# A change to a kernel

A Trainium2 kernel in Tile. Each change is traced through the code before it is run; then its result is given, and at the end why.

## The inputs

From the reference program:

~~~python
kernel_name = 'mk_seq_postln_d1_jaxref_r8_3449e5'
~~~

The reference program's inputs, by name, type and shape:

~~~text
L0_attn_x: float32 [2, 1024, 256]
L0_attn_Wq: float32 [256, 256]
L0_attn_Wk: float32 [256, 64]
L0_attn_Wv: float32 [256, 64]
L0_attn_Wo: float32 [256, 256]
L0_ffn_router_w: float32 [8, 256]
L0_ffn_gate_up_proj: float32 [8, 256, 1024]
L0_ffn_down_proj: float32 [8, 512, 256]
L0_ffn_shared_gate_w: float32 [256, 512]
L0_ffn_shared_up_w: float32 [256, 512]
L0_ffn_shared_down_w: float32 [512, 256]
~~~

## The kernel

This version passes the check below. Parts that the changes do not touch are left out, as marked.

~~~python
from contextlib import ExitStack
import concourse.bass as bass
import concourse.tile as tile
from concourse import mybir
from concourse.bass import ts
from concourse.masks import make_identity
from concourse._compat import with_exitstack
F32 = mybir.dt.float32
I32 = mybir.dt.int32
AF = mybir.ActivationFunctionType
ALU = mybir.AluOpType
AX = mybir.AxisListType
PSUM = bass.MemoryType.PSUM
P = 128
N_HEAD = 16
N_KV = 4
REP = N_HEAD // N_KV
HD = 16
PAD = 32
ROW_POS = 0
ROW_MAX = 1
ROW_HEAD = 16
EPS = 1e-5
MASKED = -3.0e38
def alibi_slopes():
    start = 2.0 ** (-(2.0 ** (-(4 - 3))))
    return [start * start**i for i in range(N_KV)]
@with_exitstack
def attn_moe_postln_kernel(
# ... lines 30 to 43 left out
):
    nc = tc.nc
    B, T, C = x.shape
    E, _, F2 = gate_up.shape
    FF = F2 // 2
    KC = C // P
    FC = FF // P
    QT = T // P
    NTT = B * QT
    TB = 512
    TPB = TB // P
    HALF = N_KV // 2
    NS = NTT + E - 1
    ROW = C + 4
# ... lines 58 to 60 left out
    const = ctx.enter_context(tc.tile_pool(name="const", bufs=1))
    stat = ctx.enter_context(tc.tile_pool(name="stat", bufs=4))
    attn_scope = ExitStack()
    acon = attn_scope.enter_context(tc.tile_pool(name="acon", bufs=1))
    xs = const.tile([P, NTT, C], F32, tag="xs", name="xs")
    wq_raw = acon.tile([P, KC, C], F32, tag="wq_raw", name="wq_raw")
    wk_raw = acon.tile([P, KC, N_KV * HD], F32, tag="wk_raw", name="wk_raw")
    wv_sb = acon.tile([P, KC, N_KV * HD], F32, tag="wv", name="wv_sb")
    wo_sb = acon.tile([P, KC, C], F32, tag="wo", name="wo_sb")
    rw_raw = acon.tile([E, C], F32, tag="rw_raw", name="rw_raw")
# ... lines 71 to 78 left out
    sh_gu = const.tile([P, KC, F2], F32, tag="sh_gu", name="sh_gu")
    sh_d = const.tile([P, FC, C], F32, tag="sh_d", name="sh_d")
# ... lines 81 to 83 left out
    ident = const.tile([P, P], F32, tag="ident", name="ident")
    make_identity(nc, ident)
    neg_half = const.tile([P, 1], F32, tag="neg_half", name="neg_half")
    nc.gpsimd.memset(neg_half, -0.5)
    wq_pad = acon.tile([P, KC, REP, N_KV, PAD], F32, tag="wq_pad", name="wq_pad")
    wk_pad = acon.tile([P, KC, N_KV, PAD], F32, tag="wk_pad", name="wk_pad")
# ... lines 90 to 104 left out
    rowsel = acon.tile([P, 2], F32, tag="rowsel", name="rowsel")
    qbias = acon.tile([P, 1], F32, tag="qbias", name="qbias")
    slopes = acon.tile([P, N_KV], F32, tag="slopes", name="slopes")
# ... lines 108 to 114 left out
    kaug = acon.tile([P, T], F32, tag="kaug", name="kaug")
    nc.gpsimd.iota(
        kaug, [[1, T]], base=0, channel_multiplier=0, allow_small_or_imprecise_dtypes=True
    )
    nc.vector.tensor_scalar(kaug, kaug, rowsel[:, 0:1], rowsel[:, 1:2], ALU.mult, ALU.add)
    mnegs = []
    for i in range(2):
        m = acon.tile([P, REP, N_KV, PAD], F32, tag=f"mneg{i}", name=f"mneg{i}")
        nc.gpsimd.memset(m, 0.0)
        mnegs.append(m)
    vs = []
    for b in range(B):
        v = acon.tile([P, QT, N_KV, PAD], F32, tag=f"v{b}", name=f"v_{b}")
# ... lines 128 to 130 left out
    iota_e = const.tile([P, E], F32, tag="iota_e", name="iota_e")
# ... lines 132 to 134 left out
    x1T = const.tile([P, KC, NTT * P], F32, tag="x1T", name="x1T")
    rwT = acon.tile([P, KC, E], F32, tag="rwT", name="rwT")
    logits = const.tile([P, NTT, E], F32, tag="logits", name="logits")
    slot_x = tc.dram_tile([NS * P, ROW], F32, name="slot_x")
    slot_z = tc.dram_tile([NS * P, C], F32, name="slot_z")
    empty = acon.tile([P, ROW], F32, tag="empty", name="empty")
# ... lines 141 to 150 left out
    def layernorm(t):
        st = stat.tile([P, nc.vector.BN_STATS_DIM], F32, tag="bn", name="bn")
        mv = stat.tile([P, nc.vector.BN_AGGR_DIM], F32, tag="mv", name="mv")
        rstd = stat.tile([P, 1], F32, tag="rstd", name="rstd")
        nc.vector.bn_stats(st, t)
        nc.vector.bn_aggr(mv, st)
        nc.vector.tensor_scalar_add(rstd, mv[:, 1:2], EPS)
        nc.gpsimd.tensor_tensor(rstd, rstd, neg_half, ALU.pow)
        nc.vector.tensor_scalar(t, t, mv[:, 0:1], rstd, ALU.subtract, ALU.mult)
    with (
        tc.tile_pool(name="xT", bufs=1) as xTp,
        tc.tile_pool(name="qk", bufs=2) as qkp,
        tc.tile_pool(name="probT", bufs=4) as ptp,
        tc.tile_pool(name="rowmax", bufs=2) as mp,
        tc.tile_pool(name="y", bufs=2) as yp,
        tc.tile_pool(name="ps_st", bufs=3, space=PSUM) as ps_st,
        tc.tile_pool(name="ps_y", bufs=1, space=PSUM) as ps_y,
        tc.tile_pool(name="ps_m", bufs=1, space=PSUM) as ps_m,
        tc.manual_schedule(engines={mybir.EngineType.PE}),
    ):
        rps = ps_m.tile([P, KC, E], F32, tag="m", name="rps")
        for c in range(KC):
            nc.tensor.transpose(rps[:, c, :], rw_raw[:, ts(c, P)], ident[:E, :E])
        nc.vector.tensor_copy(rwT, rps)
        qT, kT, xT = {}, {}, {}
        def do_xT(b, i):
            if i == 0:
                xT[b] = xTp.tile([P, KC, T], F32, tag="xT", name=f"xT_{b}")
            for c in range(KC):
                tp = ps_m.tile([P, 4, P], F32, tag="m", name="xtp")
                for j in range(4):
                    nc.tensor.transpose(tp[:, j, :], xs[:, b * QT + i + j, ts(c, P)], ident)
                nc.scalar.copy(xT[b][:, c, i * P : (i + 4) * P], tp.rearrange("p a b -> p (a b)"))
                yield
        def project(dst, b, w, i):
            for c in range(KC):
                nc.tensor.matmul(
                    dst,
                    lhsT=w(c),
                    rhs=xT[b][:, c, i : i + 512],
                    start=(c == 0),
                    stop=(c == KC - 1),
                )
        def do_k(b, i):
            if i == 0:
                kT[b] = qkp.tile([P, T], F32, tag="kT", name=f"kT_{b}")
                qT[b] = qkp.tile([P, REP, T], F32, tag="qT", name=f"qT_{b}")
            pj = ps_m.tile([P, 512], F32, tag="m", name="kpj")
            project(pj, b, lambda c: wk_pad[:, c].rearrange("p g d -> p (g d)"), i)
            nc.vector.tensor_add(kT[b][:, i : i + 512], pj, kaug[:, i : i + 512])
            yield
        def do_q(b, i, wide):
            if wide:
                for r in range(0, REP, 2):
                    pj = ps_st.tile([P, 2, 512], F32, tag="st", name="qpj")
                    for j in range(2):
                        project(
                            pj[:, j],
                            b,
                            lambda c, r=r + j: wq_pad[:, c, r].rearrange("p g d -> p (g d)"),
                            i,
                        )
                    nc.scalar.activation(
                        qT[b][:, r : r + 2, i : i + 512], pj, AF.Identity, bias=qbias
                    )
                    yield
            else:
                for r in range(REP):
                    pj = ps_m.tile([P, 512], F32, tag="m", name="qpj")
                    project(
                        pj, b, lambda c, r=r: wq_pad[:, c, r].rearrange("p g d -> p (g d)"), i
                    )
                    nc.scalar.activation(
                        qT[b][:, r, i : i + 512], pj, AF.Identity, bias=qbias
                    )
                    yield
        def do_v(b, i):
            pv = ps_m.tile([P, 4, N_KV, HD], F32, tag="m", name="pv")
            for j in range(4):
                for c in range(KC):
                    nc.tensor.matmul(
                        pv[:, j].rearrange("p g d -> p (g d)"),
                        lhsT=xT[b][:, c, ts(i + j, P)],
                        rhs=wv_sb[:, c, :],
                        start=(c == 0),
                        stop=(c == KC - 1),
                    )
            nc.vector.tensor_copy(vs[b][:, i : i + 4, :, 0:HD], pv)
            yield
        def projections(b, i, wide=False):
            yield from do_xT(b, i)
            yield from do_k(b, i * P)
            yield from do_q(b, i * P, wide)
            yield from do_v(b, i)
        def s_units(b, qt):
            units = [(0, REP, qt, 1)]
            done = 0
            while done < qt:
                n = 4 if qt - done >= 4 else 2 if qt - done >= 2 else 1
                units += [(r, 4 // n, done, n) for r in range(0, REP, 4 // n)]
                done += n
            return [(b, qt, k, *u) for k, u in enumerate(units)]
        rowmax, parts = {}, {}
        def start_s(unit, h):
            b, qt, k, r0, nr, key, n = unit
            if k == 0 and (b, qt) not in rowmax:
                rowmax[b, qt] = (
                    mp.tile([P, N_KV, REP, P], F32, tag="diag", name="diag"),
                    mp.tile([P, N_KV, REP, 4], F32, tag="past", name="past"),
                )
                parts[b, qt] = {qt: 0}
            parts[b, qt].setdefault(key, len(parts[b, qt]))
            sp = ps_st.tile([P, HALF, 512], F32, tag="st", name="s_ps")
            mms = []
            for r in range(nr):
                for j in range(HALF):
                    rows = slice((h * HALF + j) * PAD, (h * HALF + j + 1) * PAD)
                    mms.append(
                        lambda r=r, j=j, rows=rows: nc.tensor.matmul(
                            sp[:, j, r * n * P : (r + 1) * n * P],
                            lhsT=qT[b][rows, r0 + r, ts(qt, P)],
                            rhs=kT[b][rows, key * P : (key + n) * P],
                            start=True,
                            stop=True,
                        )
                    )
            return sp, mms
        def end_s(unit, h, sp, last):
            b, qt, k, r0, nr, key, n = unit
            diag, past = rowmax[b, qt]
            gs = slice(h * HALF, (h + 1) * HALF)
            if k:
                nc.vector.tensor_reduce(
                    past[:, gs, r0 : r0 + nr, parts[b, qt][key]],
                    sp.rearrange("p j (r k) -> p j r k", r=nr),
                    AX.X,
                    ALU.max,
                    negate=True,
                )
            else:
                nc.scalar.copy(diag[:, gs].rearrange("p g r k -> p g (r k)"), sp)
                if last:
                    nc.gpsimd.affine_select(
                        out=diag,
                        in_=diag,
                        pattern=[[0, REP * N_KV], [-1, P]],
                        compare_op=ALU.is_ge,
                        fill=MASKED,
                        base=0,
                        channel_multiplier=1,
                    )
                    nc.vector.tensor_reduce(
                        past[:, :, :, 0], diag, AX.X, ALU.max, negate=True
                    )
        qS = {}
        def spread_maxima(b, qt):
            past = rowmax.pop((b, qt))[1]
            mneg = mnegs[qt % 2]
            nc.vector.tensor_reduce(
                mneg[:, :, :, ROW_MAX].rearrange("p r g -> p g r"),
                past[:, :, :, : len(parts[b, qt])],
                AX.X,
                ALU.min,
            )
            mT = ps_m.tile([P, REP, P], F32, tag="m", name="mT")
            for r in range(REP):
                nc.tensor.transpose(mT[:, r, :], mneg[:, r].rearrange("p g d -> p (g d)"), ident)
            q = mp.tile([P, REP, P], F32, tag="qS", name="qS")
            nc.vector.tensor_add(q, qT[b][:, :, ts(qt, P)], mT)
            qS[b, qt] = q
        probs, yTs = {}, {}
        def start_t(b, qt, kt, h):
            tp = ps_st.tile([P, HALF, 512], F32, tag="st", name="t_ps")
            mms = []
            for j in range(HALF):
                rows = slice((h * HALF + j) * PAD, (h * HALF + j + 1) * PAD)
                mms.append(
                    lambda j=j, rows=rows: nc.tensor.matmul(
                        tp[:, j, :],
                        lhsT=kT[b][rows, ts(kt, P)],
                        rhs=qS[b, qt][rows].rearrange("p r q -> p (r q)"),
                        start=True,
                        stop=True,
                    )
                )
            return tp, mms
        def end_t(b, qt, kt, h, tp):
            if (b, qt, kt) not in probs:
                if kt == qt:
                    p = ptp.tile([P, N_KV, 512], F32, tag="pD", name="pD", bufs=2)
                else:
                    p = ptp.tile([P, N_KV, 512], F32, tag="pT", name="pT")
                probs[b, qt, kt] = p
            p = probs[b, qt, kt][:, h * HALF : (h + 1) * HALF, :]
            if kt == qt:
                nc.scalar.copy(p, tp)
                nc.gpsimd.affine_select(
                    out=p,
                    in_=p,
                    pattern=[[0, HALF * REP], [1, P]],
                    compare_op=ALU.is_ge,
                    fill=MASKED,
                    base=0,
                    channel_multiplier=-1,
                )
                nc.scalar.activation(p, p, AF.Exp)
            else:
                nc.scalar.activation(p, tp, AF.Exp)
        def product(b, qt, kt, start, stop):
            p = probs.pop((b, qt, kt))
            if start:
                yTs[b, qt] = ps_y.tile([P, 512], F32, tag="y", name="yT")
            for g in range(N_KV):
                nc.tensor.matmul(
                    yTs[b, qt][g * PAD : (g + 1) * PAD],
                    lhsT=vs[b][:, kt, g, :],
                    rhs=p[:, g, :],
                    start=start,
                    stop=stop,
                )
        def finish(b, qt):
            tt = b * QT + qt
            y_raw = yp.tile([P, REP, P], F32, tag="y_raw", name="y_raw")
            y_n = yp.tile([P, N_KV, REP, HD], F32, tag="y_n", name="y_n")
            y_nT = yp.tile([P, KC, P], F32, tag="y_nT", name="y_nT")
            nc.scalar.copy(y_raw.rearrange("p r q -> p (r q)"), yTs.pop((b, qt)))
            yield
            yq = ps_m.tile([P, REP, N_KV, PAD], F32, tag="m", name="yq")
            for r in range(REP):
                nc.tensor.transpose(yq[:, r].rearrange("p g d -> p (g d)"), y_raw[:, r, :], ident)
            rs = stat.tile([P, REP, N_KV], F32, tag="rs", name="rs")
            nc.vector.reciprocal(rs, yq[:, :, :, HD])
            nc.vector.tensor_mul(
                y_n.rearrange("p g r d -> p r g d"),
                yq[:, :, :, 0:HD],
                rs.unsqueeze(3).broadcast_to([P, REP, N_KV, HD]),
            )
            yield
            tp = ps_m.tile([P, KC, P], F32, tag="m", name="ytp")
            for c in range(KC):
                nc.tensor.transpose(
                    tp[:, c, :], y_n.rearrange("p g r d -> p (g r d)")[:, ts(c, P)], ident
                )
            nc.scalar.copy(y_nT, tp)
            yield
            o_ps = ps_m.tile([P, C], F32, tag="m", name="o_ps")
            for c in range(KC):
                nc.tensor.matmul(
                    o_ps, lhsT=y_nT[:, c, :], rhs=wo_sb[:, c, :], start=(c == 0), stop=(c == KC - 1)
                )
            nc.vector.tensor_add(xs[:, tt, :], xs[:, tt, :], o_ps)
            layernorm(xs[:, tt, :])
            yield
            yield
            tp = ps_m.tile([P, KC, P], F32, tag="m", name="x1tp")
            for c in range(KC):
                nc.tensor.transpose(tp[:, c, :], xs[:, tt, ts(c, P)], ident)
            nc.scalar.copy(x1T[:, :, ts(tt, P)], tp)
            yield
            lg = ps_m.tile([P, E], F32, tag="m", name="lg")
            for c in range(KC):
                nc.tensor.matmul(
                    lg,
                    lhsT=x1T[:, c, ts(tt, P)],
                    rhs=rwT[:, c, :],
                    start=(c == 0),
                    stop=(c == KC - 1),
                )
            nc.vector.tensor_copy(logits[:, tt, :], lg)
            yield
        order = [(0, qt) for qt in range(QT)] + [(1, qt) for qt in reversed(range(QT))]
        steps, first = [], {}
        for b, qt in order:
            first[b, qt] = len(steps)
            steps += [(b, qt, kt) for kt in [qt, *range(qt)]]
        queue = [(u, first[b, qt] - 2) for b, qt in order for u in s_units(b, qt)]
        def run(*bursts):
            bursts = [list(m) for m in bursts]
            while any(bursts):
                for m in bursts:
                    for mm in m[:HALF]:
                        mm()
                    del m[:HALF]
        def s_alone():
            unit, _ = queue.pop(0)
            sps = [start_s(unit, h) for h in range(2)]
            run(*[m for _, m in sps])
            for h in range(2):
                end_s(unit, h, sps[h][0], h == 1)
        def drain(pieces, n):
            for _ in range(n):
                next(pieces, None)
        for _ in projections(0, 0, wide=True):
            pass
        later_half = projections(0, 4)
        s_alone()
        while queue[0][1] < 0:
            drain(later_half, 2)
            s_alone()
        spread_maxima(*order[0])
        fill = (p for i in (0, 4) for p in projections(1, i))
        products, posts = [], []
        def next_product():
            args, _ = products.pop(0)
            product(*args)
            if args[4]:
                posts.append(finish(*args[:2]))
        def next_posts():
            for p in list(posts):
                if next(p, posts) is posts:
                    posts.remove(p)
        def between(n, nxt):
            for _ in range(2):
                if products and products[0][1] <= n:
                    next_product()
            if nxt and n + 1 == first[nxt]:
                spread_maxima(*nxt)
            elif n >= 2:
                next(fill, None)
        for n, (b, qt, kt) in enumerate(steps):
            k = order.index((b, qt))
            nxt = order[k + 1] if k + 1 < len(order) else None
            want = 0
            for i, (_, due) in enumerate(queue):
                want = max(want, -(-(i + 1) // max(1, due - n + 1)))
            unit = queue.pop(0)[0] if queue else None
            want -= 1
            if unit:
                for h in range(2):
                    s = start_s(unit, 1 - h)
                    t = start_t(b, qt, kt, h)
                    run(s[1], t[1])
                    end_s(unit, 1 - h, s[0], h == 1)
                    end_t(b, qt, kt, h, t[0])
                    if h == 0:
                        between(n, nxt)
            else:
                ts_ = [start_t(b, qt, kt, h) for h in range(2)]
                run(*[m for _, m in ts_])
                for h in range(2):
                    end_t(b, qt, kt, h, ts_[h][0])
                between(n, nxt)
            while want > 0:
                s_alone()
                want -= 1
            next_posts()
            if n < 2:
                drain(later_half, 2)
            if kt != qt:
                products.append(((b, qt, kt, kt == 0, False), n + 1))
            if n + 1 == first.get(nxt, len(steps)):
                products.append(((b, qt, qt, qt == 0, True), n + 2 if qt == 0 else n + 1))
        while products or posts:
            if products:
                next_product()
            next_posts()
    attn_scope.close()
    with (
        tc.tile_pool(name="wgu", bufs=1) as wgup,
        tc.tile_pool(name="route", bufs=1) as rp,
        tc.tile_pool(name="h", bufs=2) as hp,
        tc.tile_pool(name="act", bufs=2) as actp,
        tc.tile_pool(name="slot", bufs=4) as slp,
        tc.tile_pool(name="ps_gu", bufs=2, space=PSUM) as ps_gu,
        tc.tile_pool(name="ps_d", bufs=2, space=PSUM) as ps_d,
        tc.tile_pool(name="ps_t", bufs=1, space=PSUM) as ps_t,
        tc.manual_schedule(engines={mybir.EngineType.PE}),
    ):
        wgu = wgup.tile([P, E, KC, F2], F32, tag="wgu", name="wgu")
        wd = wgup.tile([P, E, FC, C], F32, tag="wd", name="wd")
# ... lines 521 to 524 left out
        ones = rp.tile([P, P], F32, tag="ones", name="ones")
        nc.gpsimd.memset(ones, 1.0)
        before = rp.tile([P, P], F32, tag="before", name="before")
# ... lines 528 to 536 left out
        same_e = rp.tile([P, E], F32, tag="same_e", name="same_e")
# ... lines 538 to 540 left out
        earlier = rp.tile([P, NTT, E], F32, tag="earlier", name="earlier")
# ... lines 542 to 550 left out
        upto = rp.tile([P, E, E], F32, tag="upto", name="upto")
# ... lines 552 to 561 left out
        starts = rp.tile([P, NTT], F32, tag="starts", name="starts")
# ... lines 563 to 565 left out
        number = rp.tile([P, NS], F32, tag="number", name="number")
# ... lines 567 to 570 left out
        top = rp.tile([P, NTT], F32, tag="top", name="top")
        nc.vector.tensor_reduce(top, logits, AX.X, ALU.max)
        hot = rp.tile(full, F32, tag="hot", name="hot")
# ... lines 574 to 576 left out
        first_e = rp.tile([P, NTT], F32, tag="first_e", name="first_e")
        nc.vector.tensor_reduce(first_e, hot, AX.X, ALU.min)
        nc.vector.tensor_tensor(hot, hot, first_e.unsqueeze(2).broadcast_to(full), ALU.is_equal)
        sig = rp.tile([P, NTT], F32, tag="sig", name="sig")
        nc.scalar.activation(sig, top, AF.Sigmoid)
        xe = rp.tile([P, NTT, ROW], F32, tag="xe", name="xe")
# ... lines 583 to 589 left out
        slots = rp.tile([P, NTT], I32, tag="slots", name="slots")
        tile_e = rp.tile([P, NS], I32, tag="tile_e", name="tile_e")
        total = rp.tile([P, P], F32, tag="total", name="total")
        hot2 = hot.rearrange("p t e -> p (t e)")
        def count():
            tot = ps_t.tile([P, FC, P], F32, tag="t", name="tot")
            nc.tensor.matmul(tot[:, 0, 0:1], lhsT=hot2, rhs=ones[:, 0:1], start=True, stop=True)
            nc.vector.tensor_scalar_mul(total, ones, tot[:, 0, 0:1])
        def place():
            rank = ps_t.tile([P, FC, P], F32, tag="t", name="rank")
# ... lines 600 to 608 left out
            many = rp.tile([P, E, NTT], F32, tag="many", name="many")
            tiles = rp.tile([P, E], F32, tag="tiles", name="tiles")
            ends = rp.tile([P, E], F32, tag="ends", name="ends")
            base = rp.tile([P, E], F32, tag="base", name="base")
            pairs = rp.tile([P, E, E], F32, tag="pairs", name="pairs")
            n_e = rp.tile([P, E], F32, tag="n_e", name="n_e")
# ... lines 615 to 627 left out
            place_f = rp.tile(full, F32, tag="place_f", name="place_f")
            slot_f = rp.tile([P, NTT], F32, tag="slot_f", name="slot_f")
# ... lines 630 to 637 left out
            past_e = rp.tile([P, NS, E], F32, tag="past_e", name="past_e")
            tile_f = rp.tile([P, NS], F32, tag="tile_f", name="tile_f")
# ... lines 640 to 648 left out
            nc.vector.tensor_copy(tile_e, tile_f)
        def scatter(to, rows, index, last, group):
            inst = nc.gpsimd.indirect_dma_start(
                out=to,
                out_offset=bass.IndirectOffsetOnAxis(ap=index, axis=0),
                in_=rows,
                in_offset=None,
                bounds_check=last,
                oob_is_err=False,
            )
            tc.declare_no_dep(inst.ins, group=group, reason="rows differ")
            tc.add_to_no_dep_group(group, inst.ins)
        def shared(tb):
            xin = x1T[:, :, ts(tb, TB)]
            h = hp.tile([P, FC, TB], F32, tag="h", name="h")
            for f in range(FC):
                gp = ps_gu.tile([P, TB], F32, tag="g", name="gp")
                up = ps_gu.tile([P, TB], F32, tag="u", name="up")
# ... lines 667 to 675 left out
                sg = actp.tile([P, TB], F32, tag="sg", name="sg")
# ... lines 677 to 679 left out
        def shared_down(tb, h):
            for i in range(TPB):
                dp = ps_d.tile([P, C], F32, tag="d", name="dp")
# ... lines 683 to 693 left out
        def fetch(i):
            row = slp.tile([P, ROW], F32, tag="row", name="row")
            nc.sync.dma_start(out=row, in_=slot_x[ts(i, P), :])
            return row
        def fetch_z(i):
            z = slp.tile([P, C], F32, tag="z", name="z")
            nc.sync.dma_start(out=z, in_=slot_z[ts(i, P), :])
            return z
        def turn(row):
            tp = ps_t.tile([P, FC, P], F32, tag="t", name="xtp")
            for c in range(KC):
                nc.tensor.transpose(tp[:, c, :], row[:, ts(c, P)], ident)
            xT = slp.tile([P, KC, P], F32, tag="xT", name="slot_xT")
            nc.scalar.copy(xT, tp[:, :KC, :])
            return xT
        def gate_and_up(xT, e):
            gp = ps_gu.tile([P, FF], F32, tag="g", name="gp")
            up = ps_gu.tile([P, FF], F32, tag="u", name="up")
# ... lines 712 to 720 left out
            sg = actp.tile([P, FF], F32, tag="sg", name="sg")
            nc.scalar.activation(sg, gp, AF.Silu)
            h = slp.tile([P, FF], F32, tag="slot_h", name="slot_h", bufs=2)
            nc.vector.tensor_mul(h, sg, up)
            return h
        def turn_h(h):
            tp = ps_t.tile([P, FC, P], F32, tag="t", name="htp")
            for f in range(FC):
                nc.tensor.transpose(tp[:, f, :], h[:, ts(f, P)], ident)
            hT = slp.tile([P, FC, P], F32, tag="hT", name="slot_hT", bufs=2)
            nc.scalar.copy(hT, tp)
            return hT
        def down_and_norm(row, z, hT, e):
            dp = ps_d.tile([P, C], F32, tag="d", name="dp")
# ... lines 735 to 743 left out
            layernorm(z)
# ... lines 745 to 751 left out
        def expert_of(i):
            return nc.values_load(
                tile_e[0:1, i : i + 1],
                engines=(mybir.EngineType.PE,),
                min_val=0,
                max_val=E - 1,
                skip_runtime_bounds_check_because="a count of at most E, bounded by E - 1",
            )
# ... lines 760 to 789 left out
_INS = [
# ... lines 791 to 802 left out
_OUTS = [((2, 1024, 256), "float32")]
def kernel(**inputs):
# ... lines 805 to 810 left out
    arrays, args = {}, []
    for name in _INS:
        a = _np.ascontiguousarray(inputs[name])
        arrays[f"in_{name}_dram"] = a
        args.append(
            nc.dram_tensor(
# ... lines 817 to 819 left out
    for i, (shape, dtype) in enumerate(_OUTS):
        dt = _mybir.dt.from_np(_np.dtype(dtype))
        args.append(nc.dram_tensor(f"out_{i}_dram", shape, dt, kind="ExternalOutput").ap())
# ... lines 823 to 828 left out
~~~

## The check

Each version is built for the chip and then run in the instruction-level simulator with its race detector on. The run must end, and the outputs must be finite and agree with the reference within bounds. A version can fail by a data race, a semaphore race, a deadlock, NaN or inf, wrong values, a read of memory that it has not written, or a refusal by the build. The simulator fills memory that was never written with NaN and refuses most reads of bytes that still belong to an earlier tile. Tile gives a tile its slot at its first write; tiles of one tag take their slots in the order in which the code first writes them, while other ready work may be reordered; a deadlock over slots is found when the kernel is built. The race detector takes semaphore waits and drains, with what follows from them, as order. Queue order serves between TensorE's matmuls and transposes, except in the row-tile case below; on another engine it does not order a compute instruction's write after an earlier compute instruction's read, whatever the distance. It also counts as data races, when nothing orders them, two engines on one PSUM bank and 32-partition quadrant, reads included; two matmuls from different row tiles of one tiling mode into one bank and quadrant; and two Pool instructions in which different Q7 cores both read or both write the same 16 partitions, the cores being counted from each operand's start partition. A wait on an engine's compute instruction covers its earlier compute instructions. Most reads of SBUF or PSUM bytes last written under another tensor's name are refused, padding included.

## Change 1, to the kernel above

~~~diff
--- before.py
+++ after.py
@@ -22,6 +22,13 @@
 ROW_HEAD = 16
 EPS = 1e-5
 MASKED = -3.0e38
+LEAD = 10
+MANUAL = {
+    mybir.EngineType.PE,
+    mybir.EngineType.DVE,
+    mybir.EngineType.Activation,
+    mybir.EngineType.Pool,
+}
 def alibi_slopes():
     start = 2.0 ** (-(2.0 ** (-(4 - 3))))
     return [start * start**i for i in range(N_KV)]
@@ -156,7 +163,9 @@
         nc.vector.bn_aggr(mv, st)
         nc.vector.tensor_scalar_add(rstd, mv[:, 1:2], EPS)
         nc.gpsimd.tensor_tensor(rstd, rstd, neg_half, ALU.pow)
-        nc.vector.tensor_scalar(t, t, mv[:, 0:1], rstd, ALU.subtract, ALU.mult)
+        return lambda: nc.vector.tensor_scalar(
+            t, t, mv[:, 0:1], rstd, ALU.subtract, ALU.mult
+        )
     with (
         tc.tile_pool(name="xT", bufs=1) as xTp,
         tc.tile_pool(name="qk", bufs=2) as qkp,
@@ -166,67 +175,42 @@
         tc.tile_pool(name="ps_st", bufs=3, space=PSUM) as ps_st,
         tc.tile_pool(name="ps_y", bufs=1, space=PSUM) as ps_y,
         tc.tile_pool(name="ps_m", bufs=1, space=PSUM) as ps_m,
-        tc.manual_schedule(engines={mybir.EngineType.PE}),
+        tc.manual_schedule(engines=MANUAL),
     ):
-        rps = ps_m.tile([P, KC, E], F32, tag="m", name="rps")
-        for c in range(KC):
-            nc.tensor.transpose(rps[:, c, :], rw_raw[:, ts(c, P)], ident[:E, :E])
-        nc.vector.tensor_copy(rwT, rps)
         qT, kT, xT = {}, {}, {}
-        def do_xT(b, i):
-            if i == 0:
+        def pj_tile(name):
+            return ps_m.tile([P, 512], F32, tag="m", name=name)
+        def turn_x(b, c, i):
+            if b not in xT:
                 xT[b] = xTp.tile([P, KC, T], F32, tag="xT", name=f"xT_{b}")
-            for c in range(KC):
-                tp = ps_m.tile([P, 4, P], F32, tag="m", name="xtp")
-                for j in range(4):
-                    nc.tensor.transpose(tp[:, j, :], xs[:, b * QT + i + j, ts(c, P)], ident)
-                nc.scalar.copy(xT[b][:, c, i * P : (i + 4) * P], tp.rearrange("p a b -> p (a b)"))
-                yield
-        def project(dst, b, w, i):
+                kT[b] = qkp.tile([P, T], F32, tag="kT", name=f"kT_{b}")
+                qT[b] = qkp.tile([P, REP, T], F32, tag="qT", name=f"qT_{b}")
+            tp = pj_tile("xtp")
+            for j in range(4):
+                nc.tensor.transpose(tp[:, ts(j, P)], xs[:, b * QT + i + j, ts(c, P)], ident)
+            nc.scalar.copy(xT[b][:, c, i * P : (i + 4) * P], tp)
+        def project(dst, b, w, cols):
             for c in range(KC):
                 nc.tensor.matmul(
-                    dst,
-                    lhsT=w(c),
-                    rhs=xT[b][:, c, i : i + 512],
-                    start=(c == 0),
-                    stop=(c == KC - 1),
-                )
-        def do_k(b, i):
-            if i == 0:
-                kT[b] = qkp.tile([P, T], F32, tag="kT", name=f"kT_{b}")
-                qT[b] = qkp.tile([P, REP, T], F32, tag="qT", name=f"qT_{b}")
-            pj = ps_m.tile([P, 512], F32, tag="m", name="kpj")
-            project(pj, b, lambda c: wk_pad[:, c].rearrange("p g d -> p (g d)"), i)
-            nc.vector.tensor_add(kT[b][:, i : i + 512], pj, kaug[:, i : i + 512])
-            yield
-        def do_q(b, i, wide):
-            if wide:
-                for r in range(0, REP, 2):
-                    pj = ps_st.tile([P, 2, 512], F32, tag="st", name="qpj")
-                    for j in range(2):
-                        project(
-                            pj[:, j],
-                            b,
-                            lambda c, r=r + j: wq_pad[:, c, r].rearrange("p g d -> p (g d)"),
-                            i,
-                        )
-                    nc.scalar.activation(
-                        qT[b][:, r : r + 2, i : i + 512], pj, AF.Identity, bias=qbias
-                    )
-                    yield
-            else:
-                for r in range(REP):
-                    pj = ps_m.tile([P, 512], F32, tag="m", name="qpj")
-                    project(
-                        pj, b, lambda c, r=r: wq_pad[:, c, r].rearrange("p g d -> p (g d)"), i
-                    )
-                    nc.scalar.activation(
-                        qT[b][:, r, i : i + 512], pj, AF.Identity, bias=qbias
-                    )
-                    yield
-        def do_v(b, i):
-            pv = ps_m.tile([P, 4, N_KV, HD], F32, tag="m", name="pv")
-            for j in range(4):
+                    dst, lhsT=w(c), rhs=xT[b][:, c, cols], start=(c == 0), stop=(c == KC - 1)
+                )
+        def wq_of(r):
+            return lambda c: wq_pad[:, c, r].rearrange("p g d -> p (g d)")
+        def wk_of(c):
+            return wk_pad[:, c].rearrange("p g d -> p (g d)")
+        def do_k(b, i, n):
+            cols = slice(i * P, (i + n) * P)
+            pj = pj_tile("kpj")[:, : n * P]
+            project(pj, b, wk_of, cols)
+            nc.vector.tensor_add(kT[b][:, cols], pj, kaug[:, cols])
+        def do_q(b, r, i, n):
+            cols = slice(i * P, (i + n) * P)
+            pj = pj_tile("qpj")[:, : n * P]
+            project(pj, b, wq_of(r), cols)
+            nc.scalar.activation(qT[b][:, r, cols], pj, AF.Identity, bias=qbias)
+        def do_v(b, i, n):
+            pv = pj_tile("pv")[:, : n * N_KV * HD].rearrange("p (j g d) -> p j g d", j=n, d=HD)
+            for j in range(n):
                 for c in range(KC):
                     nc.tensor.matmul(
                         pv[:, j].rearrange("p g d -> p (g d)"),
@@ -235,13 +219,35 @@
                         start=(c == 0),
                         stop=(c == KC - 1),
                     )
-            nc.vector.tensor_copy(vs[b][:, i : i + 4, :, 0:HD], pv)
-            yield
-        def projections(b, i, wide=False):
-            yield from do_xT(b, i)
-            yield from do_k(b, i * P)
-            yield from do_q(b, i * P, wide)
-            yield from do_v(b, i)
+            nc.vector.tensor_copy(vs[b][:, i : i + n, :, 0:HD], pv)
+        def projections(b, i):
+            for c in range(KC):
+                yield 2, lambda c=c: turn_x(b, c, i)
+            for j in (0, 2):
+                yield 4, lambda j=j: do_k(b, i + j, 2)
+            for j in (0, 2):
+                for r in range(REP):
+                    yield 4, lambda r=r, j=j: do_q(b, r, i + j, 2)
+            for j in (0, 2):
+                yield 4, lambda j=j: do_v(b, i + j, 2)
+        def first_projections():
+            b, cols = 0, slice(0, 512)
+            xT[b] = xTp.tile([P, KC, T], F32, tag="xT", name=f"xT_{b}")
+            kT[b] = qkp.tile([P, T], F32, tag="kT", name=f"kT_{b}")
+            qT[b] = qkp.tile([P, REP, T], F32, tag="qT", name=f"qT_{b}")
+            tp = ps_st.tile([P, KC, 512], F32, tag="st", name="xtp0")
+            for c in range(KC):
+                for j in range(4):
+                    nc.tensor.transpose(tp[:, c, ts(j, P)], xs[:, j, ts(c, P)], ident)
+            nc.scalar.copy(xT[b][:, 0, cols], tp[:, 0])
+            nc.vector.tensor_copy(xT[b][:, 1, cols], tp[:, 1])
+            do_k(b, 0, 4)
+            for r in range(0, REP, 2):
+                pj = ps_st.tile([P, 2, 512], F32, tag="st", name="qpj0")
+                for j in range(2):
+                    project(pj[:, j], b, wq_of(r + j), cols)
+                    nc.scalar.activation(qT[b][:, r + j, cols], pj[:, j], AF.Identity, bias=qbias)
+            do_v(b, 0, 4)
         def s_units(b, qt):
             units = [(0, REP, qt, 1)]
             done = 0
@@ -249,14 +255,14 @@
                 n = 4 if qt - done >= 4 else 2 if qt - done >= 2 else 1
                 units += [(r, 4 // n, done, n) for r in range(0, REP, 4 // n)]
                 done += n
-            return [(b, qt, k, *u) for k, u in enumerate(units)]
+            return [(b, qt, *u) for u in units]
         rowmax, parts = {}, {}
         def start_s(unit, h):
-            b, qt, k, r0, nr, key, n = unit
-            if k == 0 and (b, qt) not in rowmax:
+            b, qt, r0, nr, key, n = unit
+            if (b, qt) not in rowmax:
                 rowmax[b, qt] = (
                     mp.tile([P, N_KV, REP, P], F32, tag="diag", name="diag"),
-                    mp.tile([P, N_KV, REP, 4], F32, tag="past", name="past"),
+                    mp.tile([P, N_KV, REP, 4], F32, tag="past", name="past", bufs=6),
                 )
                 parts[b, qt] = {qt: 0}
             parts[b, qt].setdefault(key, len(parts[b, qt]))
@@ -276,10 +282,10 @@
                     )
             return sp, mms
         def end_s(unit, h, sp, last):
-            b, qt, k, r0, nr, key, n = unit
+            b, qt, r0, nr, key, n = unit
             diag, past = rowmax[b, qt]
             gs = slice(h * HALF, (h + 1) * HALF)
-            if k:
+            if key != qt:
                 nc.vector.tensor_reduce(
                     past[:, gs, r0 : r0 + nr, parts[b, qt][key]],
                     sp.rearrange("p j (r k) -> p j r k", r=nr),
@@ -287,34 +293,41 @@
                     ALU.max,
                     negate=True,
                 )
-            else:
-                nc.scalar.copy(diag[:, gs].rearrange("p g r k -> p g (r k)"), sp)
-                if last:
-                    nc.gpsimd.affine_select(
-                        out=diag,
-                        in_=diag,
-                        pattern=[[0, REP * N_KV], [-1, P]],
-                        compare_op=ALU.is_ge,
-                        fill=MASKED,
-                        base=0,
-                        channel_multiplier=1,
-                    )
-                    nc.vector.tensor_reduce(
-                        past[:, :, :, 0], diag, AX.X, ALU.max, negate=True
+                return
+            nc.scalar.copy(diag[:, gs].rearrange("p g r k -> p g (r k)"), sp)
+            if last:
+                nc.gpsimd.affine_select(
+                    out=diag,
+                    in_=diag,
+                    pattern=[[0, REP * N_KV], [-1, P]],
+                    compare_op=ALU.is_ge,
+                    fill=MASKED,
+                    base=0,
+                    channel_multiplier=1,
+                )
+                for k in range(2):
+                    ks = slice(k * HALF, (k + 1) * HALF)
+                    at(
+                        slot + 2 + k,
+                        lambda ks=ks: nc.vector.tensor_reduce(
+                            past[:, ks, :, 0], diag[:, ks], AX.X, ALU.max, negate=True
+                        ),
                     )
         qS = {}
-        def spread_maxima(b, qt):
+        def join_maxima(b, qt):
             past = rowmax.pop((b, qt))[1]
-            mneg = mnegs[qt % 2]
             nc.vector.tensor_reduce(
-                mneg[:, :, :, ROW_MAX].rearrange("p r g -> p g r"),
+                mnegs[qt % 2][:, :, :, ROW_MAX].rearrange("p r g -> p g r"),
                 past[:, :, :, : len(parts[b, qt])],
                 AX.X,
                 ALU.min,
             )
+        def spread_maxima(b, qt):
             mT = ps_m.tile([P, REP, P], F32, tag="m", name="mT")
             for r in range(REP):
-                nc.tensor.transpose(mT[:, r, :], mneg[:, r].rearrange("p g d -> p (g d)"), ident)
+                nc.tensor.transpose(
+                    mT[:, r, :], mnegs[qt % 2][:, r].rearrange("p g d -> p (g d)"), ident
+                )
             q = mp.tile([P, REP, P], F32, tag="qS", name="qS")
             nc.vector.tensor_add(q, qT[b][:, :, ts(qt, P)], mT)
             qS[b, qt] = q
@@ -342,20 +355,20 @@
                     p = ptp.tile([P, N_KV, 512], F32, tag="pT", name="pT")
                 probs[b, qt, kt] = p
             p = probs[b, qt, kt][:, h * HALF : (h + 1) * HALF, :]
-            if kt == qt:
-                nc.scalar.copy(p, tp)
-                nc.gpsimd.affine_select(
-                    out=p,
-                    in_=p,
-                    pattern=[[0, HALF * REP], [1, P]],
-                    compare_op=ALU.is_ge,
-                    fill=MASKED,
-                    base=0,
-                    channel_multiplier=-1,
-                )
-                nc.scalar.activation(p, p, AF.Exp)
-            else:
+            if kt != qt:
                 nc.scalar.activation(p, tp, AF.Exp)
+                return
+            nc.scalar.copy(p, tp)
+            nc.gpsimd.affine_select(
+                out=p,
+                in_=p,
+                pattern=[[0, HALF * REP], [1, P]],
+                compare_op=ALU.is_ge,
+                fill=MASKED,
+                base=0,
+                channel_multiplier=-1,
+            )
+            at(slot + 1, lambda: nc.scalar.activation(p, p, AF.Exp))
         def product(b, qt, kt, start, stop):
             p = probs.pop((b, qt, kt))
             if start:
@@ -368,13 +381,16 @@
                     start=start,
                     stop=stop,
                 )
+            if stop:
+                posts.append([slot + 1, finish(b, qt)])
+                posts[-1].append(next(posts[-1][1]))
         def finish(b, qt):
             tt = b * QT + qt
             y_raw = yp.tile([P, REP, P], F32, tag="y_raw", name="y_raw")
             y_n = yp.tile([P, N_KV, REP, HD], F32, tag="y_n", name="y_n")
             y_nT = yp.tile([P, KC, P], F32, tag="y_nT", name="y_nT")
             nc.scalar.copy(y_raw.rearrange("p r q -> p (r q)"), yTs.pop((b, qt)))
-            yield
+            yield 2, 1
             yq = ps_m.tile([P, REP, N_KV, PAD], F32, tag="m", name="yq")
             for r in range(REP):
                 nc.tensor.transpose(yq[:, r].rearrange("p g d -> p (g d)"), y_raw[:, r, :], ident)
@@ -385,28 +401,27 @@
                 yq[:, :, :, 0:HD],
                 rs.unsqueeze(3).broadcast_to([P, REP, N_KV, HD]),
             )
-            yield
+            yield 1, 1
             tp = ps_m.tile([P, KC, P], F32, tag="m", name="ytp")
             for c in range(KC):
                 nc.tensor.transpose(
                     tp[:, c, :], y_n.rearrange("p g r d -> p (g r d)")[:, ts(c, P)], ident
                 )
             nc.scalar.copy(y_nT, tp)
-            yield
+            yield 4, 1
             o_ps = ps_m.tile([P, C], F32, tag="m", name="o_ps")
             for c in range(KC):
                 nc.tensor.matmul(
                     o_ps, lhsT=y_nT[:, c, :], rhs=wo_sb[:, c, :], start=(c == 0), stop=(c == KC - 1)
                 )
             nc.vector.tensor_add(xs[:, tt, :], xs[:, tt, :], o_ps)
-            layernorm(xs[:, tt, :])
-            yield
-            yield
+            at(slot + 2, layernorm(xs[:, tt, :]))
+            yield 1, 4
             tp = ps_m.tile([P, KC, P], F32, tag="m", name="x1tp")
             for c in range(KC):
                 nc.tensor.transpose(tp[:, c, :], xs[:, tt, ts(c, P)], ident)
             nc.scalar.copy(x1T[:, :, ts(tt, P)], tp)
-            yield
+            yield 2, 1
             lg = ps_m.tile([P, E], F32, tag="m", name="lg")
             for c in range(KC):
                 nc.tensor.matmul(
@@ -417,13 +432,16 @@
                     stop=(c == KC - 1),
                 )
             nc.vector.tensor_copy(logits[:, tt, :], lg)
-            yield
         order = [(0, qt) for qt in range(QT)] + [(1, qt) for qt in reversed(range(QT))]
         steps, first = [], {}
         for b, qt in order:
             first[b, qt] = len(steps)
             steps += [(b, qt, kt) for kt in [qt, *range(qt)]]
-        queue = [(u, first[b, qt] - 2) for b, qt in order for u in s_units(b, qt)]
+        s_queue = [u for b, qt in order for u in s_units(b, qt)]
+        slot = 0
+        deferred, posts, products = [], [], []
+        def at(when, what):
+            deferred.append((when, what))
         def run(*bursts):
             bursts = [list(m) for m in bursts]
             while any(bursts):
@@ -431,79 +449,77 @@
                     for mm in m[:HALF]:
                         mm()
                     del m[:HALF]
-        def s_alone():
-            unit, _ = queue.pop(0)
+        def after_burst():
+            for d in [d for d in deferred if d[0] <= slot]:
+                deferred.remove(d)
+                d[1]()
+        def pieces(room):
+            while room > 0:
+                for p in posts:
+                    if p[0] <= slot and p[2][0] <= room:
+                        room -= p[2][0] + 2
+                        p[2] = next(p[1], None)
+                        if p[2] is None:
+                            posts.remove(p)
+                        else:
+                            p[0] = slot + p[2][1]
+                        break
+                else:
+                    if not fill or fill[0][0] > room:
+                        return
+                    room -= fill[0][0] + 2
+                    fill.pop(0)[1]()
+        def gap(room):
+            nonlocal slot
+            after_burst()
+            if products and products[0][0] <= slot:
+                product(*products.pop(0)[1])
+                room -= 4
+            for k in order:
+                if slot == 2 * first[k] - 3:
+                    join_maxima(*k)
+                if slot == 2 * first[k] - 2:
+                    spread_maxima(*k)
+                    room -= 4
+            pieces(room)
+            slot += 1
+        first_projections()
+        rps = ps_m.tile([P, KC, E], F32, tag="m", name="rps")
+        for c in range(KC):
+            nc.tensor.transpose(rps[:, c, :], rw_raw[:, ts(c, P)], ident[:E, :E])
+        nc.vector.tensor_copy(rwT, rps)
+        fill = list(projections(0, 4))
+        early = len(fill)
+        slot = -LEAD
+        for _ in range(LEAD):
+            unit = s_queue.pop(0)
             sps = [start_s(unit, h) for h in range(2)]
             run(*[m for _, m in sps])
             for h in range(2):
                 end_s(unit, h, sps[h][0], h == 1)
-        def drain(pieces, n):
-            for _ in range(n):
-                next(pieces, None)
-        for _ in projections(0, 0, wide=True):
-            pass
-        later_half = projections(0, 4)
-        s_alone()
-        while queue[0][1] < 0:
-            drain(later_half, 2)
-            s_alone()
-        spread_maxima(*order[0])
-        fill = (p for i in (0, 4) for p in projections(1, i))
-        products, posts = [], []
-        def next_product():
-            args, _ = products.pop(0)
-            product(*args)
-            if args[4]:
-                posts.append(finish(*args[:2]))
-        def next_posts():
-            for p in list(posts):
-                if next(p, posts) is posts:
-                    posts.remove(p)
-        def between(n, nxt):
-            for _ in range(2):
-                if products and products[0][1] <= n:
-                    next_product()
-            if nxt and n + 1 == first[nxt]:
-                spread_maxima(*nxt)
-            elif n >= 2:
-                next(fill, None)
+            gap(7)
+        for _, piece in fill:
+            piece()
+        fill = [p for i in (0, 4) for p in projections(1, i)]
         for n, (b, qt, kt) in enumerate(steps):
-            k = order.index((b, qt))
-            nxt = order[k + 1] if k + 1 < len(order) else None
-            want = 0
-            for i, (_, due) in enumerate(queue):
-                want = max(want, -(-(i + 1) // max(1, due - n + 1)))
-            unit = queue.pop(0)[0] if queue else None
-            want -= 1
-            if unit:
-                for h in range(2):
-                    s = start_s(unit, 1 - h)
-                    t = start_t(b, qt, kt, h)
-                    run(s[1], t[1])
+            unit = s_queue.pop(0) if s_queue else None
+            for h in range(2):
+                t = start_t(b, qt, kt, h)
+                s = start_s(unit, 1 - h) if unit else (None, [])
+                run(t[1], s[1])
+                end_t(b, qt, kt, h, t[0])
+                if unit:
                     end_s(unit, 1 - h, s[0], h == 1)
-                    end_t(b, qt, kt, h, t[0])
-                    if h == 0:
-                        between(n, nxt)
-            else:
-                ts_ = [start_t(b, qt, kt, h) for h in range(2)]
-                run(*[m for _, m in ts_])
-                for h in range(2):
-                    end_t(b, qt, kt, h, ts_[h][0])
-                between(n, nxt)
-            while want > 0:
-                s_alone()
-                want -= 1
-            next_posts()
-            if n < 2:
-                drain(later_half, 2)
-            if kt != qt:
-                products.append(((b, qt, kt, kt == 0, False), n + 1))
-            if n + 1 == first.get(nxt, len(steps)):
-                products.append(((b, qt, qt, qt == 0, True), n + 2 if qt == 0 else n + 1))
+                if h == 1:
+                    if kt != qt:
+                        products.append((2 * n + 2, (b, qt, kt, kt == 0, False)))
+                    if n + 1 == len(steps) or steps[n + 1][1] != qt:
+                        ready = max(2 * n + 2, 2 * first[b, qt] + 4)
+                        products.append((ready, (b, qt, qt, qt == 0, True)))
+                gap(6)
         while products or posts:
-            if products:
-                next_product()
-            next_posts()
+            gap(6)
+        after_burst()
     attn_scope.close()
     with (
         tc.tile_pool(name="wgu", bufs=1) as wgup,
@@ -741,7 +757,7 @@
                     stop=(f == FC - 1),
                 )
             nc.vector.tensor_add(z, z, dp)
-            layernorm(z)
+            layernorm(z)()
             scatter(
                 out.flatten_outer_dims(),
                 z,
~~~

### Trace

1. The diff hunk by hunk.
- New constants `LEAD = 10` and `MANUAL`; the attention block's `manual_schedule` now covers PE, DVE, Activation and Pool.
- `layernorm` returns its last `tensor_scalar` as a lambda. The callers are `finish` (deferred) and `down_and_norm` (called at once).
- Projections become (cost, lambda) pieces of 256 columns on tag "m". `first_projections` uses two-bank "st" tiles.
- `s_units` drops k; tag "past" gets `bufs=6`; the diagonal reductions are deferred by 2 and 3 slots.
- `spread_maxima` is split into `join_maxima` and `spread_maxima`; the diagonal Exp is deferred by one slot.
- `finish` yields (cost, delay) pairs. The `due` bookkeeping is replaced by `pieces(room)` and `gap(room)`.
- The condition that queues the last product is rewritten.

2. Sizes: C=256, KC=2, T=1024, QT=8, B=2. PSUM: three "st" tiles of two banks, one "y" and one "m" make 8 banks. In `first_projections`, `tp[:, 0]` goes to ScalarE and `tp[:, 1]` to VectorE; each is 512 fp32, one bank, so the two readers use different banks. The layout fits.

3. Does the deferred diag read make a slot cycle? Tag "diag" has 2 buffers. Lead units 0, 1, 3 and 6 are the diagonals of qt 0, 1, 2 and 3, at slots -10, -9, -7 and -4. The reductions of qt0 come at slots -8 and -7. The Activation copy for qt2 at slot -7 is traced before qt0's second reduction. That reduction waits on no instruction of slot -7, and no earlier DVE instruction does, so DVE reaches it and Activation follows. No cycle.

4. Is `past` complete at `join_maxima`? A query tile has qt+1 units and qt+1 steps, so its last unit has index first+qt and, with ten led, runs at step first+qt-10. For qt=7 that is step first-3, ending at slot 2·first-5. The join is at `slot == 2 * first[k] - 3`, which is later. For (0,0) the reductions end at -7 and the join is at -3. Closed by those numbers.

5. qS has 2 buffers. (0,1) is spread at slot 0, in the gap between the halves of step 0, and first read in step 1. (0,2) is spread at slot 4, after the last use of (0,0). The deferred Exp of the second half runs at slot 2·first+2; the diagonal product is ready no earlier than 2·first+4. Fine.

6. Are the K and Q of batch 1 written before the S units of batch 1 read them? The old code did `next(fill, None)` once per step from n=2. Now fill advances only in `pieces`, after posts, with `room` 6, less 4 for a product and 4 for a spread, and each piece costs its number plus 2. Unit 36 is the diagonal of (1,7); it is popped at step 26, so its matmuls precede gap 52. It reads `kT[b][rows, key * P : ...]` and `qT` at columns 896 to 1023. These come from `do_k(1, 6, 2)` and `do_q(1, r, 6, 2)`; the last of them is piece 26 of the 28.

7. Gaps 0 to 51 by hand.
- Products run at slots 4; 6, 7; 10, 12, 13; 16, 18, 20, 21; 24, 26, 28, 30, 31; 34, 36, 38, 40, 42, 43; 46, 48, 50. In these gaps room is at most 2, so no cost-4 piece fits (`fill[0][0] > room`).
- Slot 0 spreads (0,1), room 2: piece 1, a `turn_x`. Slot 1: piece 2, leaving room 2. Slots 2 and 3: the two `do_k` pieces of the first half.
- Slot 5 goes to the first post (cost 2, leaving 2); 8 to its cost 4; 9 and 11 to the second post; 14, 15, 17, 19, 22, 23 and 25 to posts. A post of cost 1 leaves 3, still under 4.
- Slot 27 is free: piece 5. The fourth post has 29, the fifth has 32, 33 and 35. Slot 37: piece 6. Slots 39, 41, 44, 45 and 47 go to posts; slot 49: piece 7; 51 goes to a post.
So about 7 pieces are out, where 26 are needed. An error of several gaps in this count does not bridge 19.

8. What exists at step 26? `turn_x` made the dictionary entries, so there is no KeyError. `kT[1]` has columns 0 to 511 written, `qT[1]` columns 0 to 255 of three r. The matmuls of unit 36 read columns 896 to 1023 of both, with no writer earlier in the code. Dependency tracking makes the later writes wait for the read; it cannot move them ahead. Tag "kT" has two slots and batch 0 holds the other, so no earlier tile is seen to own these bytes. They hold the NaN fill, and scores go to PSUM as NaN.

9. Second place: `steps[n + 1][1] != qt`. The order is (0,7) followed by (1,7). At n=35, `steps[36]` is (1,7,7), whose qt is 7 as well, so the test is false. The product (0,7,7) with stop=True is never queued, `finish(0, 7)` never runs, and `x1T` columns 896 to 1023 and `logits[:, 7, :]` are left unwritten. `tensor_reduce(top, logits, ...)` reads all of logits. The old test compared with `first.get(nxt, len(steps))` and did not have this gap. These tiles lie in `const`, opened first, so their missing bytes are NaN too unless unseen lines fill them.

10. Remaining places. `layernorm(z)()` runs its lambda at once. `mv` and `rstd` have four buffers, and a deferred layernorm waits two slots. Posts end by `p[2] is None`. The partly left out functions are not guessed at.

11. Weighing. Two faults are certain on every schedule, because they lie in the traced order and the Python lists. The first met is the S matmul of (1,7) at step 26, reading K and Q columns not yet projected; the second is the missing finish of (0,7). Both read SBUF bytes that no tile wrote before, which the simulator has filled with NaN. The forecast is therefore NaN on the way, with a reported never-written read as the near alternative. No cycle that would stop the build first was found.

Verdict before the run: it produces NaN or inf (chance of passing: 3 in 100).

### Result

The version read memory that it had not written, or went out of bounds.

~~~text
RuntimeError: Attempt to read data for sbuf tensor qT_1_512 (id: 49) accessed memory that's uninitialized
~~~

## Trying a fix

Steps 6 to 8 found it: `qT_1` in the message is the batch-1 Q tile that unit 36 reads; 512 and id 49 are the tool's labels. Fill needs a deadline, so the step loop forces it. Step 9's missing last product is mended too.

~~~diff
--- before.py
+++ after.py
@@ -503,4 +503,6 @@
         fill = [p for i in (0, 4) for p in projections(1, i)]
         for n, (b, qt, kt) in enumerate(steps):
+            while len(fill) > max(0, 26 - n):
+                fill.pop(0)[1]()
             unit = s_queue.pop(0) if s_queue else None
             for h in range(2):
@@ -514,5 +516,5 @@
                     if kt != qt:
                         products.append((2 * n + 2, (b, qt, kt, kt == 0, False)))
-                    if n + 1 == len(steps) or steps[n + 1][1] != qt:
+                    if n + 1 == len(steps) or steps[n + 1][:2] != (b, qt):
                         ready = max(2 * n + 2, 2 * first[b, qt] + 4)
                         products.append((ready, (b, qt, qt, qt == 0, True)))
~~~

At most 26 - n pieces remain before step n, so all 28 precede unit 36 at step 26, and V too. Each piece evacuates its own "m" tile, so no slot cycle is added. Comparing both indices queues (0,7,7) at slot 72; it runs at 73 and its finish ends by 82, before the finish of (1,7). No memory is added. The code after step 26 has not yet been shown to run, which is the main risk. Chance of passing: 86 in 100.

The patched version passed the check.

The run confirms that the first fault is gone and that nothing it hid stops the check; the patched version was not run on a chip. The deadline cures the fault by placing the writers before the reader. It gives up part of the room budget, since forced pieces are not charged to any gap. The `[:2]` comparison is right by the code, but no run tested that hunk alone. The product (0,7,7) is appended at slot 71, with 72 as its `ready`.

## Why change 1 failed

The deciding rule is that a read needs a writer earlier in the traced order: dependency tracking orders a later write after the read and cannot supply its value. The refusal is the checker's; the order comes from the code. Before the change, `next(fill, None)` ran once in every step from step 2 that did not spread maxima, whatever else the step held. On a chip the matmul would take whatever bytes lay there, not the projected values.

The trace in hindsight. Steps 6 to 8 decided it; the recount gives the same 7 pieces by gap 51.

Four statements fail. Step 1 gives all pieces 256 columns, but `turn_x` writes 512. Step 6 says the old code took a piece "once per step from n=2", but a step that spread maxima took none. Step 8, "scores go to PSUM as NaN", is false: the run stopped at the refused read. Step 11, "NaN on the way", is false for the same reason; the read it named as "the near alternative" is what happened, and the verdict of NaN or inf falls with it.

Step 9's second fault is real in the code, but the failing run stopped before it could show. The patched version compares `[:2] != (b, qt)` and does not have it.

The slot and buffer arguments of steps 3 to 5 hold on recount.

To carry over. When filler work that produces later operands is moved from a fixed rate to leftover room, count the pieces traced before the first consumer, not just the order in the list. A group-end test on one index should be run at the seam where two groups share that index.
